# A change to a kernel

A Trainium2 kernel in Tile. Each change is traced through the code before it is run; then its result is given, and at the end why.

## The inputs

The reference program's inputs, by name, type and shape:

~~~text
x: float32 [8192, 32]
src: int32 [262144]
dst: int32 [262144]
edge_attr_32: float32 [262144, 32]
edge_attr_4: float32 [262144, 4]
edge_type_64: int32 [262144]
edge_weight: float32 [262144]
L0_gnn_weight: float32 [64, 32, 32]
L3_gnn_W1: float32 [32, 64]
L3_gnn_b1: float32 [64]
L3_gnn_W2: float32 [64, 256]
L3_gnn_b2: float32 [256]
L3_gnn_si_w0: float32 [8, 8]
L3_gnn_si_w1: float32 [8, 8]
~~~

## The kernel

This version passes the check below. Parts that the changes do not touch are left out, as marked.

~~~python
from contextlib import ExitStack
import numpy as np
import concourse.bacc as bacc
import concourse.bass as bass
import concourse.tile as tile
from concourse import mybir
from concourse._compat import with_exitstack
from concourse.bass_utils import run_bass_kernel_spmd
from concourse.masks import make_identity
FP = mybir.dt.float32
BF = mybir.dt.bfloat16
I32 = mybir.dt.int32
AF = mybir.ActivationFunctionType
OP = mybir.AluOpType
AX = mybir.AxisListType
PSUM = bass.MemoryType.PSUM
DRAM = bass.MemoryType.DRAM
P = 128
N = 8192
E = 262144
D = 32
R = 64
NB = N // P
# ... lines 24 to 27 left out
TT = E // P
GT = 8
GG = TT // GT
WS = N // GG
WT = 32
LC = 8
NC = E // P
TG = 4
# ... lines 36 to 38 left out
NG = NSLOT // GE
SG = 8
NSG = NG // SG
ST = SG * TG
NT = NSLOT // P
W = 40
BC = 16
CH = 64
CC = 512
NCC = P * D // CC
class Flow:
    def __init__(self, tc, engine, name):
        self.e, self.n, self.seen = engine, 0, {}
        self.sem = tc.alloc_semaphore(f"{name}_done")
    def after(self, *marks):
        for sem, n in filter(None, marks):
            if self.seen.get(id(sem), 0) < n:
                self.e.wait_ge(sem, n)
                self.seen[id(sem)] = n
        return self.e
    def mark(self, ins):
        ins.then_inc(self.sem, 1)
        self.n += 1
        self.seen_self = self.n
        return (self.sem, self.n)
class Landing:
    def __init__(self, tc, name):
        self.sem, self.n = tc.alloc_semaphore(name), 0
    def add(self, ins):
        ins.then_inc(self.sem, 16)
        self.n += 16
# ... lines 70 to 75 stand in the diff
    dram = ctx.enter_context(tc.tile_pool(name="fdram", bufs=1, space=DRAM))
    const = ctx.enter_context(tc.tile_pool(name="fconst", bufs=1))
# ... lines 78 to 123 stand in the diff
                v = v.rearrange("p (a b c) -> p a b c", b=shape[1], c=shape[2])
            elif len(shape) == 4:
                v = v.rearrange("p (a b c d) -> p a b c d", b=shape[1], c=shape[2], d=shape[3])
# ... lines 127 to 179 stand in the diff
                    c = (2 * k + h) * 512
# ... lines 181 to 234 stand in the diff
            lo, hi = 0, LC
            while 4 * (d0 + lo) + j < 0:
                lo += 1
            while 4 * (d0 + hi - 1) + j >= GG:
                hi -= 1
# ... lines 240 to 336 stand in the diff
    hs = cut(3, 512)
    si_s, sis = cut(P), cut(P)
    z = cut(NB, D)
    zx = cut(2, P)
    ef = cut(3, 2, 512)
    sh = cut(3, WT, 4)
    a0 = cut(2, WT, 16)
    vs = cut(WT, 8, 3)
    a1 = cut(WT, 8)
    vm = cut(2, WT, 3, 8)
    MW = 344
    NP, NO = 5, 5
    p = cut(NP, 4, MW)
    pr = cut(2, 4, 64)
    red = cut(2, 4, 8)
    oh = cut(NO, 4, P)
    r1 = cut(24)
    S.after(*free)
    V.after(*free)
    c_ld = Landing(tc, "ld_c")
    for q in range(4):
        c_ld.add(S.e.dma_start(w1_s[q * D:(q + 1) * D, :], w1))
    c_ld.add(S.e.dma_start(b1_s[0:64], b1))
    c_ld.add(S.e.dma_start(w2_s[0:65], w2))
    zm = V.mark(V.e.memset(si_s, 0.0))
    for k in range(3):
        hm = V.mark(V.e.memset(hs[64:65, k], 1.0))
    S.after(zm)
    for q in range(4):
        c_in = c_ld.add(S.e.dma_start(si_s[q * D:(q + 1) * D, q * D:(q + 1) * D], si))
    e_ld = [Landing(tc, f"ld_ef{k}") for k in range(3)]
# ... lines 368 to 374 stand in the diff
        S.after(ef_free[k], sh_free[k])
        e_in = e_ld[k].add(S.e.dma_start(ef[:, k], a["ea32"][:, 2 * s:2 * s + 2, :]))
        s_in = s_ld[k].add(S.e.dma_start(sh[:, k].rearrange("p t c -> p (t c)"),
# ... lines 378 to 384 stand in the diff
        u = s % 2
        V.after(b["s"])
        sm = V.mark(V.e.tensor_scalar(shv, shv, ALPHA, None, op0=OP.mult))
        V.after(landed, sm)
        xv = xg[:, k]
        v = xv[:, :, 8:].rearrange("p t (i m) -> p t i m", m=3)
        vmk = V.mark(V.e.tensor_tensor(vs, v, shv[:, :, None, 1:4].to_broadcast([P, WT, 8, 3]), op=OP.mult))
        V.e.tensor_tensor(a0[:, u, :, 0:8], xv[:, :, 0:8], shv[:, :, 0:1].to_broadcast([P, WT, 8]), op=OP.mult)
        V.e.tensor_tensor(vm[:, u].rearrange("p t m i -> p t i m"), v,
                          shv[:, :, None, 0:1].to_broadcast([P, WT, 8, 3]), op=OP.mult)
        V.after(vmk)
        rm = V.mark(V.e.tensor_reduce(a1, vs, AX.X, OP.add))
        V.after(rm)
        b["f"] = V.mark(V.e.tensor_scalar(a0[:, u, :, 8:16], a1, float(C110), None, op0=OP.mult))
    V.after(c_in)
    V.after(V.mark(V.e.tensor_scalar(sis, si_s, float(SI), None, op0=OP.mult)))
# ... lines 401 to 407 stand in the diff
    for j in range(NB // 4):
        xv = x_b[:, 4 * j:4 * j + 4, :].rearrange("p d f -> p (d f)")
        u = j % 2
        PE.after(zf[u])
        tm = PE.mark(PE.e.transpose(bank[:, 3 + u, 0:P], xv, ident))
        A.after(tm)
        am = A.mark(A.e.activation(zx[:, u], bank[:, 3 + u, 0:P], AF.Copy))
        PE.after(am, sv)
        pm = PE.mark(PE.e.matmul(bank[:, 5 + u, 0:P], zx[:, u], sis, start=True, stop=True))
        V.after(pm)
        zf[u] = zm = V.mark(V.e.tensor_add(z[:, 4 * j:4 * j + 4, :].rearrange("p d f -> p (d f)"),
                                           bank[:, 5 + u, 0:P], xv))
    PE.after(*zf)
    A.after(c_in, hm)
    h_free = zm
    w_free = [zm, zm]
    agg_free = [zm, zm]
    quad = {}
    w_mark = {}
    nxt = [0]
    done = 0
# ... lines 429 to 432 left out
    def hidden(q):
# ... lines 434 to 436 left out
        pm = PE.mark(PE.e.matmul(bank[0:64, 2, :], w1_s[r * D:(r + 1) * D, :],
# ... lines 438 to 445 left out
    for q in range(NQ + 4):
        if q + 1 < NQ:
            hidden(q + 1)
        if q < NQ:
            k, wp = w_bank()
            PE.after(quad[q]["h"], w_free[k])
            for t in range(4):
                ins = PE.e.matmul(wp[:, t, :], hs[0:65, q % 3, t * P:(t + 1) * P], w2_s[0:65], start=True, stop=True)
# ... lines 454 to 456 left out
        if 0 <= c < NQ:
            g = c // 2
            PE.after(quad[c + 2]["v"], agg_free[g % 2] if c % 2 == 0 else None)
            for t in range(4):
                ins = PE.e.matmul(bank[:, g % 2, 0:MW], oh[:, c % NO, t, :], p[:, c % NP, t, :],
                                  start=(c % 2 == 0 and t == 0), stop=(c % 2 == 1 and t == 3))
            quad[c]["a"] = PE.mark(ins)
        prev = (V.sem, V.n)
# ... lines 465 to 471 left out
        ins = None
        if 0 <= q - 2 < NQ:
            c = q - 2
            ins = V.e.tensor_tensor(p[:, c % NP, :, 320:344].rearrange("p t (o m) -> p t o m", m=3),
# ... lines 476 to 478 left out
        if 0 <= q - 1 < NQ:
            ins = V.e.tensor_reduce(red[:, (q - 1) % 2], pr[:, (q - 1) % 2].rearrange("p t (o i) -> p t o i", i=8),
                                    AX.X, OP.add)
        if q < NQ:
# ... lines 483 to 497 left out
            ins = one_hot(oh[:, q % NO], 4 * q, 4)
        if ins is not None:
# ... lines 500 to 504 left out
                if q % 8 == 7:
                    taken[batch[s]["xg"]] = d
            if 0 <= q - 2 < NQ and (q - 2) % 8 == 7:
                s = (q - 2) // 8
                sh_free[s % 3] = d
                if s + 3 < NS:
                    fetch(s + 3)
        c = q - 3
        if 0 <= c < NQ and c % 2 == 1:
            g = c // 2
            V.after(quad[c]["a"])
            V.e.tensor_reduce(win[:, g, 0:8], bank[:, g % 2, 0:128].rearrange("p (o k) -> p o k", k=16), AX.X, OP.add)
            rm = V.mark(V.e.tensor_reduce(r1, bank[:, g % 2, 128:320].rearrange("p (mo i) -> p mo i", i=8), AX.X, OP.add))
            V.after(rm)
            gm = V.mark(V.e.tensor_tensor(win[:, g, 8:].rearrange("p (o m) -> p o m", m=3),
                                          bank[:, g % 2, 320:344].rearrange("p (o m) -> p o m", m=3),
                                          r1.rearrange("p (m o) -> p o m", o=8), op=OP.add))
# ... lines 522 to 528 stand in the diff
    nc = tc.nc
    V, A, G, T = nc.vector, nc.scalar, nc.gpsimd, nc.tensor
    dram = ctx.enter_context(tc.tile_pool(name="dram", bufs=1, space=DRAM))
    const = ctx.enter_context(tc.tile_pool(name="const", bufs=1))
    recs = dram.tile([NSLOT, W], FP, name="recs")
    ytab = dram.tile([N * R, D], FP, name="ytab")
    xtabs = [dram.tile([N, D], FP, name=f"xtab{i}") for i in range(3)]
    parts = [dram.tile([NG, P, D], FP, name=f"parts{i}") for i in range(4)]
    ident = const.tile([P, P], FP, name="ident")
    make_identity(nc, ident)
    iota_n = const.tile([P, P], FP, name="iota_n")
    G.iota(iota_n, pattern=[[1, P]], base=0, channel_multiplier=0, allow_small_or_imprecise_dtypes=True)
    iota_p = const.tile([P, 1], FP, name="iota_p")
    G.iota(iota_p, pattern=[[0, 1]], base=0, channel_multiplier=1, allow_small_or_imprecise_dtypes=True)
    eps = const.tile([P, 1], FP, name="eps")
    V.memset(eps, EPS)
    ones_f = const.tile([P, P], FP, name="ones_f")
    V.memset(ones_f, 1.0)
    gsel = const.tile([P, 5, NB], FP, name="gsel")
    with ExitStack() as ph:
        big = ph.enter_context(tc.tile_pool(name="big", bufs=1))
        wk = ph.enter_context(tc.tile_pool(name="wk", bufs=2))
        rp = ph.enter_context(tc.tile_pool(name="rp", bufs=3))
        ps = ph.enter_context(tc.tile_pool(name="ps", bufs=1, space=PSUM))
# ... lines 553 to 561 left out
        V.tensor_scalar(bk_i, dst_i, 7, None, op0=OP.arith_shift_right)
        bk = big.tile([P, NC], BF, name="bk")
        V.tensor_copy(bk, bk_i)
        lo_i = big.tile([P, NC], I32, name="lo_i")
        V.tensor_scalar(lo_i, dst_i, 127, None, op0=OP.bitwise_and)
# ... lines 567 to 570 left out
        upper = big.tile([P, P], FP, name="upper")
        V.tensor_scalar(upper, iota_n, iota_p, None, op0=OP.is_gt)
# ... lines 573 to 585 left out
        T.matmul(nb_ps, cnt, ones_f, start=True, stop=True)
# ... lines 587 to 596 left out
        G.iota(gid, pattern=[[P, 5]], base=0, channel_multiplier=1, allow_small_or_imprecise_dtypes=True)
# ... lines 598 to 609 left out
        half = big.tile([P, NB, 2], FP, name="half")
        G.iota(half, pattern=[[2, NB], [0, 2]], base=0, channel_multiplier=0, allow_small_or_imprecise_dtypes=True)
        par_i = big.tile([P, 1], I32, name="par_i")
        G.iota(par_i, pattern=[[0, 1]], base=0, channel_multiplier=1)
        par_j = big.tile([P, 1], I32, name="par_j")
        V.tensor_scalar(par_j, par_i, 1, None, op0=OP.bitwise_and)
# ... lines 616 to 622 left out
        T.matmul(pre_ps, m2, pn, start=True, stop=True)
        pre = big.tile([P, 2], FP, name="pre")
# ... lines 625 to 635 left out
        V.tensor_scalar(s_(4), s_(3), float(GE), s_(2), op0=OP.mult, op1=OP.add)
# ... lines 637 to 640 left out
        G.iota(jv, pattern=[[1, half_ge]], base=0, channel_multiplier=0, allow_small_or_imprecise_dtypes=True)
        V.tensor_scalar(s_(7), par, float(half_ge), None, op0=OP.mult)
        jw = big.tile([P, half_ge], FP, name="jw")
        V.tensor_scalar(jw, jv, s_(7), None, op0=OP.add)
        used = big.tile([P, half_ge], FP, name="used")
        V.tensor_scalar(used, jw, s_(1), s_(6), op0=OP.is_lt, op1=OP.mult)
        ppos = big.tile([P, half_ge], I32, name="ppos")
        V.scalar_tensor_tensor(ppos, jw, s_(5), used, op0=OP.add, op1=OP.add)
# ... lines 649 to 657 left out
        G.iota(iota_b, pattern=[[1, NB], [0, BC]], base=0, channel_multiplier=0, allow_small_or_imprecise_dtypes=True)
        before = big.tile([P, BC, BC], BF, name="before")
        V.tensor_tensor(before, iota_n[:, :BC, None].to_broadcast([P, BC, BC]),
                        iota_n[:, None, :BC].to_broadcast([P, BC, BC]), op=OP.is_gt)
        w0_s = big.tile([D, R * D], FP, name="w0_s")
# ... lines 663 to 668 left out
            xT = wk.tile([D, P], FP, name="xT")
            A.activation(xT, tp, AF.Copy)
            yp = ps.tile([P, R * D], FP, name="py")
            for k in range(4):
                T.matmul(yp[:, k * 512:(k + 1) * 512], xT, w0_s[:, k * 512:(k + 1) * 512], start=True, stop=True)
            ys = wk.tile([P, R * D], FP, name="ys")
# ... lines 675 to 677 left out
        V.tensor_scalar(run, gstart, float(GE), None, op0=OP.mult)
# ... lines 679 to 686 left out
            rec = rp.tile([P, CH, W], FP, name="rec")
# ... lines 688 to 705 left out
                oh = wk.tile([P, NB, BC], BF, name="oh")
# ... lines 707 to 710 left out
                pp = ps.tile([P, 2, NB], FP, name="pp", bufs=2)
                T.matmul(pp[:, 0], upper_b, s, start=True, stop=True)
                T.matmul(pp[:, 1], ones_b, s, start=True, stop=True)
                base = wk.tile([P, NB], FP, name="base")
# ... lines 715 to 729 left out
    keep = ctx.enter_context(tc.tile_pool(name="keep", bufs=1))
# ... lines 731 to 736 left out
        G.indirect_dma_start(out=dest, out_offset=None, in_=table,
                             in_offset=bass.IndirectOffsetOnAxis(ap=idx, axis=0))
    def layer(l, table, x_in, x_out):
        with ExitStack() as ph:
            sb = ph.enter_context(tc.tile_pool(name=f"sb{l}", bufs=2))
            pst = ph.enter_context(tc.tile_pool(name=f"ps{l}", bufs=1, space=PSUM))
# ... lines 743 to 764 left out
                idx = sb.tile([P, ST], I32, name="idx", bufs=3)
                V.tensor_copy(idx, meta[:, ts, 1 if l == 0 else 0])
                xg = sb.tile([P, ST, D], FP, name="xg", bufs=3)
# ... lines 768 to 770 left out
                    msg = sb.tile([P, ST, D], FP, name="msg")
# ... lines 772 to 778 left out
                    oh = sb.tile([P, TG, P], FP, name="oh", bufs=4)
# ... lines 780 to 787 left out
        with ExitStack() as ph:
            sb = ph.enter_context(tc.tile_pool(name=f"ln{l}", bufs=2))
            pst = ph.enter_context(tc.tile_pool(name=f"lnps{l}", bufs=2, space=PSUM))
# ... lines 791 to 804 left out
                acc = pst.tile([NB, CC], FP, name="acc")
# ... lines 806 to 824 left out
                yc = sb.tile([NB, nn, D], FP, name="yc")
                V.tensor_sub(yc, y, st[:, 1, :, None].to_broadcast([NB, nn, D]))
                sq = sb.tile([NB, nn, D], FP, name="sq")
# ... lines 828 to 836 left out
    def edge_products(sb, pst, g, rc, xg, w1_s, b1_s, w2_s, hts):
# ... lines 838 to 847 left out
        vm = sb.tile([P, ST, 3, 8], FP, name="vm")
        V.tensor_tensor(vm.rearrange("p t m i -> p t (m i)").rearrange("p t (m i) -> p t i m", i=8), v,
                        sh[:, :, None, 0:1].to_broadcast([P, ST, 8, 3]), op=OP.mult)
        msg = sb.tile([P, ST, D], FP, name="msg")
# ... lines 852 to 892 left out
def gnn_kernel(ctx: ExitStack, tc, x, src, dst, ea32, ea4, et, ew, w0, w1, b1, w2, si, laid, out):
    nc = tc.nc
    keep = ctx.enter_context(tc.tile_pool(name="result", bufs=1))
    res, bad = in_order(tc, x, laid, w0, w1, b1, w2, si, keep)
    n_bad = nc.values_load(bad[0:1, 0:1], min_val=0, max_val=P)
    with tc.If(n_bad == 0) as fits:
        nc.sync.dma_start(out.rearrange("(d p) f -> p d f", p=P), res)
    with fits.Else():
        any_order(tc, x, src, dst, ea32, ea4, et, ew, w0, w1, b1, w2, si, out)
def kernel(**inputs):
    g = {k: np.asarray(v) for k, v in inputs.items()}
    w0 = g["L0_gnn_weight"].transpose(1, 0, 2).reshape(D, R * D)
    w2 = np.concatenate([g["L3_gnn_W2"], g["L3_gnn_b2"][None]]).reshape(65, 4, 8, 8)
    w2 = np.concatenate([
        w2[:, [0, 3]].transpose(0, 3, 1, 2).reshape(65, 128),
        w2[:, 1].transpose(0, 2, 1).reshape(65, 64),
        w2[:, 2].transpose(0, 2, 1).reshape(65, 64)], axis=1)
    si = np.zeros((D, D), g["L3_gnn_si_w0"].dtype)
    si[:8, :8] = g["L3_gnn_si_w0"]
    for m in range(3):
        si[8 + m::3, 8 + m::3] = g["L3_gnn_si_w1"]
    arrays = {
        "x": g["x"], "src": g["src"], "dst": g["dst"], "ea32": g["edge_attr_32"], "ea4": g["edge_attr_4"],
# ... lines 916 to 922 stand in the diff
    laid = {f"laid_{k}": np.ascontiguousarray(v) for k, v in laid.items()}
    nc = bacc.Bacc("TRN2", target_bir_lowering=False, num_devices=1)
    args = [nc.dram_tensor(k, v.shape, mybir.dt.from_np(v.dtype), kind="ExternalInput").ap()
            for k, v in arrays.items()]
    more = {k[5:]: nc.dram_tensor(k, v.shape, mybir.dt.from_np(v.dtype), kind="ExternalInput").ap()
            for k, v in laid.items()}
    out = nc.dram_tensor("out_x", (N, D), FP, kind="ExternalOutput").ap()
    with tile.TileContext(nc) as tc:
        gnn_kernel(tc, *args, more, out)
    r = run_bass_kernel_spmd(nc, [arrays | laid], core_ids=[0])
    return r.results[0]["out_x"]
~~~

## The check

Each version is built for the chip and then run in the instruction-level simulator with its race detector on. The run must end, and the outputs must be finite and agree with the reference within bounds. A version can fail by a data race, a semaphore race, a deadlock, NaN or inf, wrong values, a read of memory that it has not written, or a refusal by the build. The simulator fills memory that was never written with NaN and refuses most reads of bytes that still belong to an earlier tile. Tile gives a tile its slot at its first write; tiles of one tag take their slots in the order in which the code first writes them, while other ready work may be reordered; a deadlock over slots is found when the kernel is built.

## Change 1, to the kernel above

~~~diff
--- before.py
+++ after.py
@@ -70,6 +70,11 @@
         return (self.sem, self.n)
     def mark(self):
         return (self.sem, self.n)
+MS = 64
+RG = 4
+NU = N // 8
+CB = 256
+AW = 41200
 @with_exitstack
 def in_order(ctx: ExitStack, tc, x, a, w0, w1, b1, w2, si, keep):
     nc = tc.nc
@@ -78,46 +83,51 @@
     pool = ctx.enter_context(tc.tile_pool(name="fps", bufs=1, space=PSUM))
     m = {}
     m["ytab"] = dram.tile([N * R, D], FP, name="fytab")
-    m["xtabs"] = [dram.tile([N, D], FP, name=f"fxtab{i}") for i in range(3)]
+    m["xtab"] = dram.tile([N, D], FP, name="fxtab")
+    m["hist"] = dram.tile([8, GG + 4, 16], FP, name="fhist")
+    m["amat"] = dram.tile([P, NU * 512], FP, name="famat")
+    m["cmat"] = dram.tile([P, NU * 512], BF, name="fcmat")
     def sb(name, shape, dt=FP):
         m[name] = const.tile(shape, dt, name="f_" + name)
-    for name in ("x_a", "x_b"):
-        sb(name, [P, NB, D])
-    for name, dt in (("src", I32), ("row", I32), ("rel", FP), ("ew", FP)):
+    sb("x_b", [P, NB, D])
+    for name, dt in (("src", I32), ("row", I32), ("rel", FP)):
         sb(name, [P, TT], dt)
     sb("ident", [P, P])
     sb("shift", [P, 10 * WS])
     sb("iota_s", [P, P])
-    sb("eps", [P, 1])
-    sb("ones", [P, 1])
-    sb("ok", [P, 4])
-    sb("win", [P, GG, D])
-    sb("xg", [P, 4, WT, D])
+    sb("stack", [P, D])
+    sb("upper", [P, P])
+    sb("small", [P, 8])
     sb("lnf", [P, 3, LC * D])
     sb("lns", [P, 4, LC])
-    sb("arena", [P, 24 * 1024 - 512])
+    sb("arena", [P, AW])
     m["bank"] = pool.tile([P, 8, 512], FP, name="bank")
-    res = keep.tile([P, NB, D], FP, name="res")
+    res = keep.tile([P, NB, D], FP, name="x_a")
+    m["x_a"] = res
     bad = keep.tile([1, 1], I32, name="bad")
     with tc.tile_critical():
-        raw_layers(tc, x, a, w0, w1, b1, w2, si, m, res, bad)
+        raw_layers(tc, x, a, w0, w1, b1, w2, si, m, bad)
     return res, bad
-def raw_layers(tc, x, a, w0, w1, b1, w2, si, m, res, bad):
+def raw_layers(tc, x, a, w0, w1, b1, w2, si, m, bad):
     nc = tc.nc
     PE, V, A, G, S = (Flow(tc, e, n) for e, n in ((nc.tensor, "pe"), (nc.vector, "dve"), (nc.scalar, "act"),
                                                   (nc.gpsimd, "pool"), (nc.sync, "sp")))
     bank, arena = m["bank"], m["arena"]
-    x_a, x_b, src, row, rel, ew = (m[k] for k in ("x_a", "x_b", "src", "row", "rel", "ew"))
-    ident, shift, eps, ok, win, xg = (m[k] for k in ("ident", "shift", "eps", "ok", "win", "xg"))
-    ytab, xtabs = m["ytab"], m["xtabs"]
+    x_a, x_b, src, row, rel = (m[k] for k in ("x_a", "x_b", "src", "row", "rel"))
+    ident, shift, stack, small = (m[k] for k in ("ident", "shift", "stack", "small"))
+    iota_s = m["iota_s"]
+    ytab, xtab, hist, amat, cmat = (m[k] for k in ("ytab", "xtab", "hist", "amat", "cmat"))
     class Carve:
-        def __init__(self):
-            self.at = 0
-        def __call__(self, *shape, parts=P):
+        def __init__(self, at=0):
+            self.at = at
+        def __call__(self, *shape, dt=FP, parts=P):
             n = int(np.prod(shape))
-            v = arena[:parts, self.at:self.at + n]
-            self.at += n
-            assert self.at <= arena.shape[1], self.at
+            words = n if dt != BF else n // 2
+            v = arena[:parts, self.at:self.at + words]
+            if dt != FP:
+                v = v.bitcast(dt)
+            self.at += words
+            assert self.at <= AW, self.at
             if len(shape) == 2:
                 v = v.rearrange("p (a b) -> p a b", b=shape[1])
             elif len(shape) == 3:
@@ -127,53 +137,105 @@
             return v
     def load(q, sem, dest, source):
         return Landing(tc, sem).add(q.e.dma_start(dest, source))
+    def now(f):
+        return (f.sem, f.n)
+    def own(f, ins):
+        mk = f.mark(ins)
+        f.after(mk)
+        return mk
+    cut = Carve()
+    meta_l = cut(P, 32, dt=BF)
+    meta_k = cut(P, 32, dt=BF)
+    meta_w = cut(P, 32)
+    oh_l = cut(2, 16, P)
+    oh_k = cut(2, 16, 2, 64)
+    st_a = cut(2, 4, 2, 256)
+    st_c = cut(2, 4, 2, 256, dt=BF)
+    xg = cut(4, WT, D)
+    oh = cut(2, 16, P)
+    win = cut(GG, D)
+    end0 = cut.at
+    cut = Carve(8192)
+    rg = cut(64, MS, 3)
+    rgi = rg.rearrange("p a b c -> p (a b c)").bitcast(I32).rearrange("p (a b c) -> p a b c", b=MS, c=3)
+    oh_hi = Carve(8192)(512, 8, dt=BF)
+    oh_lo = Carve(8192 + 2048)(512, 16, dt=BF)
+    c8 = Carve(8192 + 2048 + 4096)(GG, 16, parts=8)
+    dg = Carve(8192 + 2048 + 4096 + 4096)
+    dg4, pre, idx, idx2 = dg(4, 64), dg(2, 64), dg(64, dt=I32), dg(64, dt=I32)
+    cut = Carve(8192 + 12288)
+    ys = cut(6, R * D)
+    xT = cut(NB // 4, P)
+    w0_s = cut(R * D)
+    digits = x_b.rearrange("p d f -> p (d f)")
+    hi_b = digits[:, 0:TT // 2].bitcast(BF)
+    lo_b = digits[:, TT // 2:TT].bitcast(BF)
+    tmp = Carve(end0)
+    iota = bank[:, 7, 0:P]
+    w_ps = bank[:, 7, P:P + 384]
     x_in = load(S, "ld_x", x_a, x.rearrange("(d p) f -> p d f", p=P))
-    cut = Carve()
-    w0_s = cut(R * D)
-    xT = cut(NB // 4, P)
-    ys = cut(2, 4, R * D)
-    tmp = [m["xg"].rearrange("p k t f -> p (k t f)")[:, k * TT:(k + 1) * TT].bitcast(I32) for k in range(2)]
-    base = m["win"].rearrange("p g f -> p (g f)")[:, 0:TT].rearrange("p (g t) -> p g t", t=GT)
     w_ld = Landing(tc, "ld_w0")
     for q in range(4):
         w_in = w_ld.add(A.e.dma_start(w0_s[q * D:(q + 1) * D, :], w0))
-    et_in = load(S, "ld_et", tmp[0], a["et"])
+    dsti = rel.bitcast(I32)
+    dst_in = load(S, "ld_dst", dsti, a["dst"])
+    row_in = load(S, "ld_et", row, a["et"])
     src_in = load(A, "ld_src", src, a["src"])
-    dst_in = load(S, "ld_dst", tmp[1], a["dst"])
-    ew_in = load(A, "ld_ew", ew, a["ew"])
-    iota = bank[:, 7, 0:P]
-    ids = m["shift"][:, 96:96 + P]
+    nxt = Carve(8192)(TT, dt=I32)
+    nxt_in = load(A, "ld_nxt", nxt, a["nxt"])
+    ids = shift[:, 96:96 + P]
     z0 = V.mark(V.e.memset(shift, 0.0))
-    g0 = G.mark(G.e.iota(m["iota_s"], pattern=[[1, P]], base=0, channel_multiplier=0,
+    g0 = G.mark(G.e.iota(iota_s, pattern=[[1, P]], base=0, channel_multiplier=0,
                          allow_small_or_imprecise_dtypes=True))
-    G.mark(G.e.memset(ident, 0.0))
-    G.after((G.sem, G.n))
+    own(G, G.e.memset(ident, 0.0))
     g1 = G.mark(G.e.affine_select(out=ident, in_=ident, compare_op=OP.not_equal, fill=1.0, base=0,
                                   pattern=[[-1, P]], channel_multiplier=1))
-    g2 = G.mark(G.e.iota(base, pattern=[[WS, GG], [0, GT]], base=-WS, channel_multiplier=0,
-                         allow_small_or_imprecise_dtypes=True))
+    base = Carve(8192 + 2048)(GG, GT, dt=I32)
+    g2 = G.mark(G.e.iota(base, pattern=[[WS, GG], [0, GT]], base=-WS, channel_multiplier=0))
+    upper = m["upper"]
+    own(G, G.e.memset(upper, 1.0))
+    g3 = G.mark(G.e.affine_select(out=upper, in_=upper, compare_op=OP.is_gt, fill=0.0, base=0,
+                                  pattern=[[1, P]], channel_multiplier=-1))
+    eps, ok = small[:, 0:1], small[:, 2:6]
     V.e.memset(eps, EPS)
-    V.e.memset(m["ones"], 1.0)
+    V.e.memset(small[:, 1:2], 1.0)
     V.after(g0)
-    V.e.tensor_copy(iota, m["iota_s"])
+    V.e.tensor_copy(iota, iota_s)
     V.after(g1, z0)
-    v_id = V.mark(V.e.tensor_copy(ids, ident))
+    V.e.tensor_copy(ids, ident)
+    for q in range(4):
+        V.e.tensor_copy(stack[q * D:(q + 1) * D, :], ident[q * D:(q + 1) * D, q * D:(q + 1) * D])
+    v_id = V.mark(V.e.memset(small[:, 6:8], 0.0))
     PE.after(x_in, g1)
     half = {}
     for j in range(NB // 4):
-        b = 6 + j % 2 if j % 2 == 0 else 5
+        b = 5 + j % 2
         PE.after(half.get(b))
         tm = PE.mark(PE.e.transpose(bank[:, b, 0:P], x_a[:, 4 * j:4 * j + 4, :].rearrange("p d f -> p (d f)"), ident))
         V.after(tm)
         half[b] = V.mark(V.e.tensor_copy(xT[:, j, :], bank[:, b, 0:P]))
-    xt_done = half[5]
-    y_ld = [[Landing(tc, f"st_y{k}{q}") for q in range(4)] for k in range(2)]
+    V.after(src_in, row_in)
+    r0 = own(V, V.e.scalar_tensor_tensor(row, src, float(R), row, op0=OP.mult, op1=OP.add))
+    V.after(dst_in, nxt_in, g2)
+    own(V, V.e.tensor_tensor(nxt, dsti, nxt, op=OP.is_gt))
+    V.e.tensor_reduce(ok[:, 2:3], nxt, AX.X, OP.max)
+    own(V, V.e.tensor_tensor(dsti, dsti, base.rearrange("p g t -> p (g t)"), op=OP.subtract))
+    own(V, V.e.tensor_scalar(nxt, dsti, 4, None, op0=OP.arith_shift_right))
+    own(V, V.e.tensor_scalar(base.rearrange("p g t -> p (g t)"), dsti, 15, None, op0=OP.bitwise_and))
+    V.e.tensor_copy(hi_b, nxt)
+    V.e.tensor_copy(lo_b, base.rearrange("p g t -> p (g t)"))
+    own(V, V.e.tensor_copy(rel, dsti))
+    V.e.tensor_reduce(ok[:, 0:1], rel, AX.X, OP.max)
+    own(V, V.e.tensor_reduce(ok[:, 1:2], rel, AX.X, OP.min))
+    y_ld = [Landing(tc, f"st_y{k}") for k in range(6)]
     PE.after(w_in, half[6], half[5])
     freed = [None] * 3
     n = 0
     for j in range(NB // 4):
-        for k in range(2):
-            for q in range(4):
+        for q in range(4):
+            u = (4 * j + q) % 6
+            ld = y_ld[u]
+            for k in range(2):
                 yp = bank[:, 2 * (n % 3):2 * (n % 3) + 2, :]
                 PE.after(freed[n % 3])
                 for h in range(2):
@@ -181,54 +243,62 @@
                     ins = PE.e.matmul(yp[:, h], xT[q * D:(q + 1) * D, j, :], w0_s[q * D:(q + 1) * D, c:c + 512],
                                       start=True, stop=True)
                 pm = PE.mark(ins)
-                o = ys[:, j % 2, q, k * 1024:(k + 1) * 1024]
-                yf = yp.rearrange("p h c -> p (h c)")
-                ld = y_ld[j % 2][q]
-                if q % 2:
-                    V.after(pm, ld.mark() if j > 1 else None)
-                    done = V.mark(V.e.tensor_copy(o, yf))
-                else:
-                    A.after(pm, ld.mark() if j > 1 else None)
-                    done = A.mark(A.e.activation(o, yf, AF.Copy))
+                Q = V if q % 2 else A
+                Q.after(pm, ld.mark() if ld.n else None)
+                o, yf = ys[:, u, k * 1024:(k + 1) * 1024], yp.rearrange("p h c -> p (h c)")
+                done = Q.mark(Q.e.tensor_copy(o, yf) if q % 2 else Q.e.activation(o, yf, AF.Copy))
                 freed[n % 3] = done
                 n += 1
-                if k == 1:
-                    d = 4 * j + q
-                    Q = S if q % 2 else A
-                    Q.after(done)
-                    ld.add(Q.e.dma_start(ytab[d * P * R:(d + 1) * P * R, :].rearrange("(p r) f -> p (r f)", p=P),
-                                         ys[:, j % 2, q, :]))
-    y_done = [ld.mark() for lds in y_ld for ld in lds]
-    V.after(src_in, et_in, dst_in, g2)
-    r0 = V.mark(V.e.scalar_tensor_tensor(row, src, float(R), tmp[0], op0=OP.mult, op1=OP.add))
-    V.after(V.mark(V.e.tensor_copy(rel, tmp[1])))
-    V.after(V.mark(V.e.tensor_sub(rel, rel, base.rearrange("p g t -> p (g t)"))))
-    V.e.tensor_reduce(ok[:, 0:1], rel, AX.X, OP.max)
-    V.after(V.mark(V.e.tensor_reduce(ok[:, 1:2], rel, AX.X, OP.min)))
-    V.after(V.mark(V.e.tensor_scalar(ok[:, 2:3], ok[:, 0:1], float(P - 1), None, op0=OP.is_gt)))
-    om = V.mark(V.e.tensor_scalar(ok[:, 3:4], ok[:, 1:2], 0.0, ok[:, 2:3], op0=OP.is_lt, op1=OP.max))
-    PE.after(om, *freed)
-    pm = PE.mark(PE.e.matmul(bank[0:1, 0, 0:1], ok[:, 3:4], m["ones"], start=True, stop=True))
-    V.after(pm)
-    setup = V.mark(V.e.tensor_copy(bad, bank[0:1, 0, 0:1]))
-    A.after(setup)
+            d = 4 * j + q
+            Q = S if q % 2 else A
+            Q.after(done)
+            ld.add(Q.e.dma_start(ytab[d * P * R:(d + 1) * P * R, :].rearrange("(p r) f -> p (r f)", p=P), ys[:, u, :]))
+    y_done = [ld.mark() for ld in y_ld]
     g_ld = [Landing(tc, f"gath{k}") for k in range(4)]
     state = {"n": 0}
     taken = [None] * 4
-    def gathers(table, idx, s):
+    def indirect(dest, table, ix):
+        return G.e.indirect_dma_start(out=dest, out_offset=None, in_=table,
+                                      in_offset=bass.IndirectOffsetOnAxis(ap=ix, axis=0))
+    def gathers(table, ix, s):
         k = state["n"] % 4
         state["n"] += 1
         G.after(taken[k])
         for t in range(WT):
-            G.e.indirect_dma_start(out=xg[:, k, t, :], out_offset=None, in_=table[:, :],
-                                   in_offset=bass.IndirectOffsetOnAxis(ap=idx[:, s * WT + t:s * WT + t + 1], axis=0)
-                                   ).then_inc(g_ld[k].sem, 16)
+            indirect(xg[:, k, t, :], table[:, :], ix[:, s * WT + t:s * WT + t + 1]).then_inc(g_ld[k].sem, 16)
         g_ld[k].n += 16 * WT
         return k, g_ld[k].mark()
     lnf, lns = m["lnf"], m["lns"]
-    x_st = [Landing(tc, f"st_x{l}") for l in range(3)]
+    x_st = Landing(tc, "st_x")
     ln_last = [None]
-    def normalize(l, c, acc, acc_free, wins, x_in, x_out):
+    def normalize(l, c, acc, pm, x_in, x_out, x3=None):
+        ds = slice(c * LC, (c + 1) * LC)
+        y, yc, sq = (lnf[:, k].rearrange("p (d f) -> p d f", f=D) for k in range(3))
+        V.after(pm, ln_last[0])
+        read = own(V, V.e.tensor_add(y, acc.rearrange("p (d f) -> p d f", f=D), x_in[:, ds, :]))
+        own(V, V.e.tensor_reduce(lns[:, 0], y, AX.X, OP.add))
+        own(V, V.e.tensor_scalar(lns[:, 1], lns[:, 0], 1.0 / D, None, op0=OP.mult))
+        vm = V.mark(V.e.tensor_sub(yc, y, lns[:, 1, :, None].to_broadcast([P, LC, D])))
+        A.after(vm)
+        V.after(A.mark(A.e.activation(sq, yc, AF.Square)))
+        A.after(V.mark(V.e.tensor_reduce(lns[:, 2], sq, AX.X, OP.add)))
+        V.after(A.mark(A.e.activation(lns[:, 0], lns[:, 2], AF.Sqrt, bias=eps, scale=1.0 / D)))
+        own(V, V.e.reciprocal(lns[:, 3], lns[:, 0]))
+        xo = x_out[:, ds, :]
+        ln_last[0] = V.mark(V.e.tensor_tensor(xo, yc, lns[:, 3, :, None].to_broadcast([P, LC, D]), op=OP.mult))
+        if x3 is not None:
+            r1, r2 = y, sq
+            V.after(ln_last[0])
+            own(V, V.e.tensor_copy(x3[:, ds, 0:D], xo))
+            own(V, V.e.tensor_sub(r1, xo, x3[:, ds, 0:D]))
+            own(V, V.e.tensor_copy(x3[:, ds, D:2 * D], r1))
+            own(V, V.e.tensor_sub(r2, r1, x3[:, ds, D:2 * D]))
+            ln_last[0] = V.mark(V.e.tensor_copy(x3[:, ds, 2 * D:], r2))
+        if l == 2:
+            S.after(ln_last[0])
+            x_st.add(S.e.dma_start(xtab.rearrange("(d p) f -> p d f", p=P)[:, ds, :], xo))
+        return read
+    def windows(c, acc, free):
         d0 = c * LC
         todo = []
         for j in [0, 1, 2, 3, -2, -1, 4]:
@@ -240,97 +310,290 @@
             if lo < hi:
                 todo.append((j, lo, hi))
         wv = win.rearrange("p (d j) f -> p d j f", j=4)
-        PE.after(acc_free, wins)
+        PE.after(*free)
         for n, (j, lo, hi) in enumerate(todo):
             g0 = 4 * (d0 + lo) + j
             ins = PE.e.matmul(acc[:, lo * D:hi * D].rearrange("p (d f) -> p d f", f=D),
                               shift[:, P - WS * j:2 * P - WS * j], wv[:, g0 // 4:g0 // 4 + hi - lo, g0 % 4, :],
                               start=(n == 0), stop=(n == len(todo) - 1))
-        pm = PE.mark(ins)
-        ds = slice(d0, d0 + LC)
-        y, yc, sq = (lnf[:, k].rearrange("p (d f) -> p d f", f=D) for k in range(3))
-        V.after(pm, ln_last[0])
-        read = V.mark(V.e.tensor_add(y, acc.rearrange("p (d f) -> p d f", f=D), x_in[:, ds, :]))
-        V.after(read)
-        V.after(V.mark(V.e.tensor_reduce(lns[:, 0], y, AX.X, OP.add)))
-        V.after(V.mark(V.e.tensor_scalar(lns[:, 1], lns[:, 0], 1.0 / D, None, op0=OP.mult)))
-        vm = V.mark(V.e.tensor_sub(yc, y, lns[:, 1, :, None].to_broadcast([P, LC, D])))
-        A.after(vm)
-        am = A.mark(A.e.activation(sq, yc, AF.Square))
-        V.after(am)
-        vm = V.mark(V.e.tensor_reduce(lns[:, 2], sq, AX.X, OP.add))
-        A.after(vm)
-        am = A.mark(A.e.activation(lns[:, 0], lns[:, 2], AF.Sqrt, bias=eps, scale=1.0 / D))
-        V.after(am)
-        V.after(V.mark(V.e.reciprocal(lns[:, 3], lns[:, 0])))
-        ln_last[0] = V.mark(V.e.tensor_tensor(x_out[:, ds, :], yc, lns[:, 3, :, None].to_broadcast([P, LC, D]),
-                                              op=OP.mult))
-        if l < 3:
-            S.after(ln_last[0])
-            x_st[l].add(S.e.dma_start(xtabs[l].rearrange("(d p) f -> p d f", p=P)[:, ds, :], x_out[:, ds, :]))
-        return read
+        return PE.mark(ins)
     def ready(c):
         return min(GG, 4 * (LC * (c + 1) - 1) + 5)
-    NS = TT // WT
-    cut = Carve()
-    oh = cut(2, WT, P)
-    msg = cut(2, WT, D)
-    oh_free = [None, None]
-    agg_free = [setup, setup]
-    acc_free = [setup, setup]
-    last_acc = 0
     def one_hot(o, t, n):
         return V.e.tensor_tensor(o, iota[:, None, :].to_broadcast([P, n, P]),
                                  rel[:, t:t + n, None].to_broadcast([P, n, P]), op=OP.is_equal)
-    for l, (table, x_in, x_out) in enumerate(((ytab, x_a, x_b), (xtabs[0], x_b, x_a), (xtabs[1], x_a, x_b))):
-        if l == 0:
-            G.after(setup, *y_done)
-            V.after(*y_done)
-        else:
-            G.after(x_st[l - 1].mark())
-        if l == 1:
-            V.after(ew_in)
-        done = 0
-        per = 512 // D
-        for s in range(NS):
-            k, landed = gathers(table, row if l == 0 else src, s)
-            o = s % 2
-            V.after(oh_free[o])
-            for t in range(0, WT, 16):
-                om = one_hot(oh[:, o, t:t + 16], s * WT + t, 16)
-            om = V.mark(om)
-            mv = xg[:, k]
-            if l == 1:
-                V.after(landed)
-                mv = msg[:, o]
-                taken[k] = om = V.mark(V.e.tensor_tensor(
-                    mv, xg[:, k], ew[:, s * WT:(s + 1) * WT, None].to_broadcast([P, WT, D]), op=OP.mult))
-            else:
-                PE.after(landed)
-            PE.after(om)
-            for t in range(WT):
-                g = (s * WT + t) // GT
+    v_set = now(V)
+    def count():
+        z = tmp(64, parts=8)
+        zm = V.mark(V.e.memset(z, 0.0))
+        S.after(zm)
+        h_ld = Landing(tc, "st_hist")
+        for g in (0, GG + 2):
+            h_ld.add(S.e.dma_start(hist[:, g:g + 2, :], z[:, 0:32].rearrange("p (g c) -> p g c", c=16)))
+        free, oh_done = None, None
+        for c in range(4):
+            ts = slice(512 * c, 512 * (c + 1))
+            V.after(oh_done)
+            V.e.tensor_tensor(oh_hi, iota[:, None, 0:8].to_broadcast([P, 512, 8]),
+                              hi_b[:, ts, None].to_broadcast([P, 512, 8]), op=OP.is_equal)
+            vm = V.mark(V.e.tensor_tensor(oh_lo, iota[:, None, 0:16].to_broadcast([P, 512, 16]),
+                                          lo_b[:, ts, None].to_broadcast([P, 512, 16]), op=OP.is_equal))
+            PE.after(vm, free, *freed)
+            for t in range(512):
+                g = t // GT
+                ins = PE.e.matmul(bank[0:8, 3 + g // 32, (g % 32) * 16:(g % 32) * 16 + 16], oh_hi[:, t, :], oh_lo[:, t, :],
+                                  start=(t % GT == 0), stop=(t % GT == GT - 1))
+            oh_done = PE.mark(ins)
+            A.after(oh_done)
+            free = A.mark(A.e.activation(c8[:, 64 * c:64 * (c + 1), :].rearrange("p (b g) c -> p b (g c)", b=2),
+                                         bank[0:8, 3:5, :], AF.Copy))
+        S.after(free)
+        hm = h_ld.add(S.e.dma_start(hist[:, 2:GG + 2, :], c8))
+        return hm
+    def begins(hm):
+        S.after(hm)
+        d_ld = Landing(tc, "ld_deg")
+        for i in range(4):
+            for h in range(2):
+                v = hist[2 * (3 - i) + h, i:i + GG, :].rearrange("(p b) c -> p b c", b=2)
+                dm = d_ld.add(S.e.dma_start(dg4[:, i, :].rearrange("p (b h c) -> p b h c", h=2, c=16)[:, :, h, :], v))
+        V.after(dm)
+        own(V, V.e.tensor_add(dg4[:, 0:2, :], dg4[:, 0:2, :], dg4[:, 2:4, :]))
+        own(V, V.e.tensor_add(dg4[:, 2, :], dg4[:, 0, :], dg4[:, 1, :]))
+        deg = dg4[:, 2, :]
+        own(V, V.e.tensor_copy(pre[:, 0, :], deg))
+        k = 1
+        f = 0
+        while k < 64:
+            V.e.tensor_copy(pre[:, 1 - f, 0:k], pre[:, f, 0:k])
+            own(V, V.e.tensor_add(pre[:, 1 - f, k:], pre[:, f, k:], pre[:, f, 0:64 - k]))
+            k *= 2
+            f = 1 - f
+        vm = own(V, V.e.tensor_sub(pre[:, 1 - f, :], pre[:, f, :], deg))
+        PE.after(vm, g3)
+        pm = PE.mark(PE.e.matmul(bank[:, 3, 0:1], upper, pre[:, f, 63:64], start=True, stop=True))
+        V.after(pm)
+        own(V, V.e.tensor_copy(small[:, 7:8], bank[:, 3, 0:1]))
+        own(V, V.e.tensor_scalar(idx, pre[:, 1 - f, :], small[:, 7:8], None, op0=OP.add))
+        own(V, V.e.tensor_scalar(idx2, idx, RG - 1, None, op0=OP.bitwise_and))
+        own(V, V.e.tensor_scalar(idx, idx, RG.bit_length() - 1, None, op0=OP.arith_shift_right))
+        im = own(V, V.e.tensor_tensor(pre[:, f, :], idx2, deg, op=OP.add))
+        own(V, V.e.tensor_reduce(ok[:, 3:4], pre[:, f, :], AX.X, OP.max))
+        own(V, V.e.tensor_scalar(ok[:, 0:1], ok[:, 0:1], float(P - 1), None, op0=OP.is_gt))
+        own(V, V.e.tensor_scalar(ok[:, 1:2], ok[:, 1:2], 0.0, ok[:, 0:1], op0=OP.is_lt, op1=OP.max))
+        own(V, V.e.tensor_scalar(ok[:, 2:3], ok[:, 2:3], 0.0, ok[:, 1:2], op0=OP.is_gt, op1=OP.max))
+        om = V.mark(V.e.tensor_scalar(ok[:, 3:4], ok[:, 3:4], float(MS), ok[:, 2:3], op0=OP.is_gt, op1=OP.max))
+        PE.after(om)
+        pm = PE.mark(PE.e.matmul(bank[0:1, 4, 0:1], ok[:, 3:4], small[:, 1:2], start=True, stop=True))
+        V.after(pm)
+        own(V, V.e.tensor_copy(bad, bank[0:1, 4, 0:1]))
+        return im
+    def records(im):
+        node = tmp(64)
+        nm = G.mark(G.e.iota(node, pattern=[[1, 64]], base=0, channel_multiplier=64,
+                             allow_small_or_imprecise_dtypes=True))
+        G.after(im)
+        r_ld = Landing(tc, "ld_rec")
+        for k in range(64):
+            rm = r_ld.add(indirect(rg[:, k].rearrange("p s f -> p (s f)"), a["rec"], idx[:, k:k + 1]))
+        return nm, node, rm
+    def slots(nm, node, rm):
+        V.after(nm, rm)
+        keyi, key = rgi[:, :, :, 1], rg[:, :, :, 1]
+        srci, srcf = rgi[:, :, :, 0], rg[:, :, :, 0]
+        hold = Carve(4096)(64, MS)
+        holdi = hold.rearrange("p a b -> p (a b)").bitcast(I32).rearrange("p (a b) -> p a b", b=MS)
+        own(V, V.e.tensor_copy(key, keyi))
+        V.e.tensor_scalar(holdi, srci, 7, None, op0=OP.arith_shift_right)
+        own(V, V.e.tensor_tensor(key, key, node[:, :, None].to_broadcast([P, 64, MS]), op=OP.subtract))
+        own(V, V.e.tensor_scalar(key, key, 0.0, 1000.0, op0=OP.not_equal, op1=OP.mult))
+        own(V, V.e.tensor_scalar(srci, srci, 127, None, op0=OP.bitwise_and))
+        V.e.tensor_copy(srcf, srci)
+        own(V, V.e.tensor_copy(hold, holdi))
+        vm = V.mark(V.e.tensor_tensor(key, key, hold, op=OP.add))
+        PE.after(vm)
+        free = [None] * 4
+        n = 0
+        for f, dest in ((0, meta_l), (1, meta_k), (2, meta_w)):
+            for k4 in range(8):
+                b = n % 4
+                n += 1
+                PE.after(free[b])
+                for k in range(4):
+                    kp = 4 * k4 + k
+                    ins = PE.e.transpose(bank[:, 3 + b, k * P:(k + 1) * P],
+                                         rg[:, 2 * kp:2 * kp + 2, :, f].rearrange("p h s -> p (h s)"), ident)
+                pm = PE.mark(ins)
+                A.after(pm)
+                free[b] = A.mark(A.e.activation(dest[:, :, 4 * k4:4 * k4 + 4].rearrange("p n k -> p k n"),
+                                                bank[:, 3 + b, :].rearrange("p (k n) -> p k n", n=P), AF.Copy))
+        return now(A)
+    oh_used = [None, None]
+    bank_free = [None, None]
+    st_ld = [Landing(tc, f"st_m{k}") for k in range(2)]
+    w_up = [None]
+    units = [0]
+    def matrices(i):
+        b, pp, k0 = i % 2, i // 2, 16 * (i % 2)
+        WB = 24
+        if i % WB == 0:
+            n = min(WB * 16, CB * 16 - i * 16)
+            own(V, V.e.tensor_copy(w_ps[:, 0:n], meta_w.rearrange("p n k -> p (n k)")[:, i * 16:i * 16 + n]))
+        V.after(oh_used[b])
+        own(V, V.e.tensor_tensor(oh_k[:, b, :, 0, :], iota[:, None, 0:64].to_broadcast([P, 16, 64]),
+                                 meta_k[:, pp, k0:k0 + 16, None].to_broadcast([P, 16, 64]), op=OP.is_equal))
+        V.e.tensor_tensor(oh_l[:, b], iota[:, None, :].to_broadcast([P, 16, P]),
+                          meta_l[:, pp, k0:k0 + 16, None].to_broadcast([P, 16, P]), op=OP.is_equal)
+        wo = (i % WB) * 16
+        vm = V.mark(V.e.tensor_tensor(oh_k[:, b, :, 1, :], oh_k[:, b, :, 0, :],
+                                      w_ps[:, wo:wo + 16, None].to_broadcast([P, 16, 64]), op=OP.mult))
+        PE.after(vm)
+        for q in range(4):
+            bk = 3 + 2 * (units[0] % 2)
+            PE.after(bank_free[units[0] % 2])
+            for j in range(4):
+                for h in range(2):
+                    hs_ = slice(64 * h, 64 * h + 64)
+                    ins = PE.e.matmul(bank[:, bk + h, :].rearrange("p (c s j) -> p c s j", s=64, j=4)[:, :, :, j],
+                                      oh_l[hs_, b, 4 * q + j, :], oh_k[hs_, b, 4 * q + j], start=True, stop=True)
+            pm = PE.mark(ins)
+            A.after(pm, st_ld[b].mark() if q == 0 and st_ld[b].n else None)
+            A.e.activation(st_c[:, b, q], bank[:, bk:bk + 2, 0:256], AF.Copy)
+            bank_free[units[0] % 2] = am = A.mark(A.e.activation(st_a[:, b, q], bank[:, bk:bk + 2, 256:512], AF.Copy))
+            units[0] += 1
+        oh_used[b] = pm
+        S.after(am)
+        st_ld[b].add(S.e.dma_start(amat[:, 2048 * i:2048 * (i + 1)], st_a[:, b].rearrange("p u h c -> p (u h c)")))
+        st_ld[b].add(S.e.dma_start(cmat[:, 2048 * i:2048 * (i + 1)], st_c[:, b].rearrange("p u h c -> p (u h c)")))
+    NS = TT // WT
+    oh_free = [None, None]
+    agg_free = [freed[0], freed[0]]
+    acc_free = [None]
+    G.after(r0, *y_done)
+    V.after(*y_done)
+    PE.after(*freed)
+    FIRST = 8
+    made = 0
+    done = 0
+    per = 512 // D
+    for s in range(NS):
+        if s == 0:
+            hm = count()
+        if s == 1:
+            im = begins(hm)
+        if s == 4:
+            nm, node, rm = records(im)
+        if s == 5:
+            am = slots(nm, node, rm)
+            V.after(am)
+        k, landed = gathers(ytab, row, s)
+        g0 = s * WT // GT
+        for h in range(2):
+            V.after(oh_free[h])
+            om = V.mark(one_hot(oh[:, h], s * WT + 16 * h, 16))
+            PE.after(landed, om)
+            for t in range(16):
+                g = (s * WT + 16 * h + t) // GT
                 bk = (g // per) % 2
                 if t % GT == 0 and g % per == 0:
                     PE.after(agg_free[bk])
                 c = g % per
-                ins = PE.e.matmul(bank[:, bk, c * D:(c + 1) * D], oh[:, o, t, :], mv[:, t, :],
+                ins = PE.e.matmul(bank[:, bk, c * D:(c + 1) * D], oh[:, h, t, :], xg[:, k, 16 * h + t, :],
                                   start=(t % GT == 0), stop=(t % GT == GT - 1))
-            oh_free[o] = pm = PE.mark(ins)
-            if l != 1:
-                taken[k] = pm
-            g += 1
-            if g % per == 0:
-                A.after(pm)
-                agg_free[bk] = am = A.mark(A.e.activation(win[:, g - per:g, :].rearrange("p g f -> p (g f)"),
-                                                          bank[:, bk, :], AF.Copy))
-                while done < NB // LC and ready(done) <= g:
-                    ac = 2 + last_acc % 2
-                    last_acc += 1
-                    acc_free[ac - 2] = normalize(l, done, bank[:, ac, 0:LC * D], acc_free[ac - 2], am, x_in, x_out)
-                    done += 1
+            oh_free[h] = pm = PE.mark(ins)
+        taken[k] = pm
+        g += 1
+        if g % per == 0:
+            A.after(pm)
+            agg_free[bk] = am = A.mark(A.e.activation(win[:, g - per:g, :].rearrange("p g f -> p (g f)"),
+                                                      bank[:, bk, :], AF.Copy))
+            while done < NB // LC and ready(done) <= g:
+                pm = windows(done, bank[:, 2, 0:LC * D], (acc_free[0], am))
+                acc_free[0] = normalize(0, done, bank[:, 2, 0:LC * D], pm, x_a, x_b)
+                done += 1
+        if s >= FIRST:
+            upto = min(CB, (s - FIRST + 1) * CB // (NS - FIRST - 1))
+            while made < upto:
+                matrices(made)
+                made += 1
+    stored = [ld.mark() for ld in st_ld]
     cut = Carve()
-    free = [oh_free[0], oh_free[1], ln_last[0]]
+    buf = [cut(16384), cut(16384)]
+    x3 = cut(NB, 3 * D, dt=BF)
+    sums = cut(2, 512)
+    end = (now(PE), now(V), now(A), *stored)
+    S.after(*end)
+    V.after(now(PE), now(A))
+    A.after(now(PE), now(V))
+    buf_free = [None, None]
+    m_ld = [Landing(tc, f"ld_m{k}") for k in range(2)]
+    seq = [(1, c) for c in range(32)] + [(2, c) for c in range(16)]
+    land = {}
+    def bring(n):
+        if n < len(seq):
+            l, c = seq[n]
+            b = n % 2
+            S.after(buf_free[b])
+            if l == 1:
+                land[n] = m_ld[b].add(S.e.dma_start(buf[b], amat[:, c * 16384:(c + 1) * 16384]))
+            else:
+                land[n] = m_ld[b].add(S.e.dma_start(buf[b].bitcast(BF), cmat[:, c * 32768:(c + 1) * 32768]))
+    bring(0)
+    bring(1)
+    PE.after(ln_last[0])
+    sum_bank = [None, None]
+    sum_free = [None, None]
+    out_free = [None, None]
+    pend = None
+    outs = [0]
+    def turn(l, c, n, am):
+        nb = 2 if l == 1 else 4
+        kk = 128 if l == 1 else 96
+        o = outs[0] % 2
+        d0 = c * nb % LC
+        PE.after(am, out_free[o] if d0 == 0 else None)
+        for d in range(nb):
+            ins = PE.e.matmul(bank[:, 2 + o, (d0 + d) * D:(d0 + d + 1) * D], sums[0:kk, n % 2, d * P:(d + 1) * P],
+                              stack[0:kk, :], start=True, stop=True)
+        sum_free[n % 2] = pm = PE.mark(ins)
+        if d0 + nb == LC:
+            out_free[o] = normalize(l, c * nb // LC, bank[:, 2 + o, 0:LC * D], pm, x_b if l == 1 else x_a,
+                                    x_a if l == 1 else x_b, x3 if l == 1 else None)
+            outs[0] += 1
+    for n, (l, c) in enumerate(seq):
+        b = n % 2
+        nn = 256 if l == 1 else 512
+        if n == 32:
+            turn(*pend)
+            pend = None
+            PE.after(ln_last[0])
+        PE.after(land[n], sum_bank[b])
+        mv = (buf[b] if l == 1 else buf[b].bitcast(BF)).rearrange("p (u h s j) -> p s u h j", h=2, s=64, j=4)
+        for s in range(64):
+            if l == 1:
+                q = s % 4
+                ins = PE.e.matmul(bank[q * D:(q + 1) * D, b, 0:256].rearrange("p (u h j) -> p u h j", h=2, j=4),
+                                  x_b[:, s, :], mv[:, s], start=(s < 4), stop=(s >= 60), tile_position=(0, q * D))
+            else:
+                ins = PE.e.matmul(bank[0:96, b, 0:512].rearrange("p (u h j) -> p u h j", h=2, j=4),
+                                  x3[:, s, :], mv[:, s], start=(s == 0), stop=(s == 63))
+        buf_free[b] = pm = PE.mark(ins)
+        bring(n + 2)
+        kk = 128 if l == 1 else 96
+        A.after(pm, sum_free[b])
+        sum_bank[b] = am = A.mark(A.e.activation(
+            sums[0:kk, b, 0:nn].rearrange("p (u j h) -> p u h j", h=2, j=4),
+            bank[0:kk, b, 0:nn].rearrange("p (u h j) -> p u h j", h=2, j=4), AF.Copy))
+        if pend:
+            turn(*pend)
+        pend = (l, c, n, am)
+    turn(*pend)
+    cut = Carve()
+    xg = cut(4, WT, D)
+    win = cut(GG, D)
+    free = [now(PE), now(V), now(A)]
+    taken[:] = [None] * 4
+    G.after(*free)
     w1_s = cut(64)
     b1_s = cut(1)
     w2_s = cut(256)
@@ -368,7 +631,7 @@
     s_ld = [Landing(tc, f"ld_sh{k}") for k in range(3)]
     ef_free, sh_free = [None] * 3, [None] * 3
     NQ = TT // 4
-    G.after(x_st[2].mark())
+    G.after(x_st.mark())
     batch = {}
     def fetch(s):
         k = s % 3
@@ -378,7 +641,7 @@
                                          a["ea4"][:, 4 * s * WT:4 * (s + 1) * WT]))
         batch[s] = dict(e=e_in, s=s_in)
     def factors(s):
-        k, landed = gathers(xtabs[2], src, s)
+        k, landed = gathers(xtab, src, s)
         b = batch[s]
         b["xg"] = k
         shv = sh[:, s % 3]
@@ -401,7 +664,7 @@
     fetch(0)
     fetch(1)
     fetch(2)
-    PE.after(*free, *agg_free)
+    PE.after(*free)
     A.after(*free)
     sv = (V.sem, V.n)
     zf = [None, None]
@@ -522,7 +785,8 @@
             agg_free[g % 2] = gm
             while done < NB // LC and ready(done) <= g + 1:
                 k, wp = w_bank()
-                w_free[k] = normalize(3, done, bank[:, 3 + 2 * k, 0:LC * D], w_free[k], gm, z, res)
+                acc = bank[:, 3 + 2 * k, 0:LC * D]
+                w_free[k] = normalize(3, done, acc, windows(done, acc, (w_free[k], gm)), z, x_a)
                 done += 1
 @with_exitstack
 def any_order(ctx: ExitStack, tc, x, src, dst, ea32, ea4, et, ew, w0, w1, b1, w2, si, out):
@@ -916,7 +1180,11 @@
         "et": g["edge_type_64"], "ew": g["edge_weight"], "w0": w0, "w1": g["L3_gnn_W1"],
         "b1": g["L3_gnn_b1"].reshape(64, 1), "w2": w2, "si": si,
     }
-    laid = {k: arrays[k].reshape(TT, P).T for k in ("src", "dst", "et", "ew")}
+    laid = {k: arrays[k].reshape(TT, P).T for k in ("src", "dst", "et")}
+    laid["nxt"] = np.append(arrays["dst"][1:], arrays["dst"][-1:]).reshape(TT, P).T
+    rec = np.stack([arrays["src"], arrays["dst"], arrays["ew"].view(np.int32)], axis=1)
+    rec = np.concatenate([rec, np.full((MS, 3), -1, np.int32)]).view(np.float32).reshape(-1, RG * 3)
+    laid["rec"] = np.concatenate([rec[k:k + E // RG + 1] for k in range(MS // RG)], axis=1)
     laid["ea4"] = arrays["ea4"].reshape(TT, P, 4).transpose(1, 0, 2).reshape(P, TT * 4)
     laid["ea32"] = arrays["ea32"].reshape(P, 4, 512, D).transpose(1, 3, 0, 2).reshape(P, P, 512)
     arrays = {f"in_{k}": np.ascontiguousarray(v) for k, v in arrays.items()}
~~~

### Trace

1. Hunks in order.
- Constants `MS`, `RG`, `NU`, `CB`, `AW = 41200`.
- DRAM tiles `xtab`, `hist`, `amat`, `cmat`; SBUF tiles `stack`, `upper`, `small`; `win` and `xg` move into `arena`; `res` doubles as `x_a`; `Carve` gains `at` and `dt`.
- Setup: arena layout, `iota`/`w_ps` in bank 7, `nxt` and `base` at words 8192 and 10240, integer work on `dsti`, `hi_b`, `lo_b`, `ok`.
- Y loop: six `ys` slots, banks 0 to 5, `y_ld`.
- `normalize` split from `windows`.
- `count`, `begins`, `records`, `slots`, `matrices` in banks 3 to 7; layers 1 and 2 by `buf`, `x3`, `sums`, `turn`.
- Renames to `x_st`, `xtab`; `agg_free` wait dropped; layer 3 writes `x_a`; host arrays `nxt`, `rec`.

2. SBUF space. Arena 41200×4 = 164800. `x_b` 8192, `src`/`row`/`rel` 24576, `ident` 512, `shift` (WS = 8192/256 = 32, 320 words) 1280, `iota_s` 512, `stack` 128, `upper` 512, `small` 32, `lnf` 3072, `lns` 128, `res` 8192, `bad` one padded row of 32. Sum 211968 against about 212,800: it fits by about 800 bytes if padding is 32 bytes per partition.

3. Carves. First cut: 2048+2048+4096 = 8192; `oh_l` to 12288, `oh_k` to 16384, `st_a` to 20480, `st_c` to 22528, `xg` to 26624, `oh` to 30720, `win` to 38912 = `end0`. `ys` runs 20480 to 32768, `xT` to 34816, `w0_s` to 36864. Second phase: 32768+3072+1024 = 36864. All stay under 41200. `ys` overlaps `xg` and `oh`; `G.after(r0, *y_done)` and `V.after(*y_done)` order those. `win` overlaps `xT` and `w0_s`; its A write follows `pm`, a later PE mark.

4. Setup neighbours on V. Does anything overwrite what an unmarked instruction reads? `V.e.tensor_reduce(ok[:, 2:3], nxt, ...)` is followed by an `own` on `dsti`, then the shift into `nxt`; the wait on that later V mark stands between. `hi_b`, `lo_b` copies are followed by `own(V, ... tensor_copy(rel, dsti))`, so `oh_hi`, which covers `nxt`, is written after them. The queue of VectorE is strict FIFO by the Trainium skill, "PSUM — Partial Sum Buffer".

5. Y loop. The order is now q outer, k inner. For j=0, q=0: n=0 goes to banks 0,1 and n=1 to banks 2,3, both from row tile 0; q=1: n=2 banks 4,5, n=3 banks 0,1 after `freed[0]`. Different row tiles never share a bank without a copy between. Slot u=(4j+q)%6 keeps the parity of q; reuse waits `ld.mark()`. The store waits `done` of k=1 on the engine that also made k=0.

6. `count`. PE writes banks 3,4 on partitions 0:8 after `free` and `*freed`. Groups of 8 matmuls run one after another at disjoint columns; each `start` clears bits only after the previous group is closed. `hist` rows 0:2 and 258:260 are zeroed from `z`, rows 2:258 come from `c8`; `hm` = 48 covers all three DMAs.

7. `begins`. `dg4` at 18432 lies past `c8` (14336 to 18432). `dm` = 128 covers eight loads. PE writes bank 3 after `vm`; is A's last read of banks 3,4 done? `free` → S → `hm` → loads → `dm` → V → `vm`: yes. In the prefix loop the unmarked copy is covered by the following `own`.

8. `records`. `rg` is 8192 to 20480 and covers `oh_hi`, `oh_lo`, `c8`, and also `dg4`, `pre` (18688), `idx` (18816 to 18880), `idx2` (18880 to 18944). Each `rg[:, k]` is 64×3 = 192 words, at 8192+192k.
- `dg4`: (18432−8192)/192 = 53.3, so k=53.
- `pre`: 10496/192 = 54.67; `pre` runs to 18816, so k=54 and k=55.
- `idx`: 10624/192 = 55.33, so k=55, words 18752 to 18944, covers all of `idx` and `idx2`.

9. Is `pre` still read after the mark G waits on? `G.after(im)` waits for `im = own(V, ... tensor_tensor(pre[:, f, :], idx2, deg ...))`. The next V line, `tensor_reduce(ok[:, 3:4], pre[:, f, :], AX.X, OP.max)`, reads `pre` after `im`. After six doublings f = 0, so it reads 18688 to 18752, inside `rg[:, 54]` (18560 to 18752). G's other waits before s=4, apart from those on its own marks in the setup, are `r0`, `y_done`, and `taken[k]`, which is None for s = 0 to 3; the wait on `taken[0]` comes in `gathers` after `records`. No wait puts that V read before the DMA write of k=54. This is an unordered read and write.

10. Does the gather overwrite its own indices? The loop issues `indirect(rg[:, k]..., a["rec"], idx[:, k:k + 1])` for k = 0 to 63 with no wait between. DMA k=55 writes 18752 to 18944. DMAs 56 to 63 read `idx[:, 56]` to `idx[:, 63]`, words 18872 to 18879, as offsets, and DMAs 0 to 55 read the earlier words. The Trainium skill, "DMA: Bandwidth & Descriptors", states that DMAs on one queue are not ordered except by the completion semaphore, and `r_ld` is waited only once, as `rm`, in `slots`. The write of k=55 is therefore unordered with the index reads of the other gathers on every schedule. If the write lands first, the offsets become record words (src, dst or float bits of a weight), which could index beyond `rec`; the conflict between accesses is already present when DMA 54 or 55 is issued, ahead of that.

11. `slots`. `hold` sits in `meta_w` (4096 to 8192); its last read is `vm`, and A writes `meta_w` only after PE marks that follow `vm`. Bank 4 was read by V for `bad` under `own`, before `vm`. The read of `srci` into `holdi` is covered by two later `own` waits before `srci` is masked.

12. `matrices`. `oh_l`, `oh_k` and `st_a` overwrite `rg` after `V.after(am)`. The h=0 and h=1 row tiles write banks `bk` and `bk + 1`, separate banks. `w_ps` is rewritten after `vm` of the previous call with no V wait on it at i=24; whether a one_hot mark intervenes does not add a wait, so this is a later write-after-read candidate on one engine. For i=255, `pp` = 127, in range.

13. Layers 1 and 2. `buf` loads wait `end`, which includes `stored`. The four column tiles of bank b lie in four quadrants, each with its own `start`. `sums` reuse waits `sum_free[b]`; `x3` is waited at n=32 through `ln_last[0]`. None of this is reached before step 8's code.

14. Weighing. The build probably fits by step 2, with some risk from the integer operands and the small margin. The first fault met is in `records` at s=4: the gathers into `rg[:, 54]` and `rg[:, 55]` write over `pre`, `idx` and `idx2` with nothing ordering them against V's reduce or against the index reads of the other gathers. It exists on every schedule, so a data race is expected; an out-of-bounds gather from corrupted indices ranks second.

Verdict before the run: it fails with a data race (chance of passing: 3 in 100).

### Result

The version failed with a data race.

~~~text
RaceCondition: Single-core race (core 0)
WRITE(f_arena_83) without proper synchronization with prior op READ(f_arena_83) which is DVE instruction #134, but this WRITE is only synchronized with DVE instructions through #133. The current op is SDMA packets on SWDGE queue 0 (qPoolDynamic) engines 0,1,2,3,4,5,6,7,8,9,10,11,12,13,14,15 (#182 on engine 0).
Prior Instruction I-3312 : DVE TensorReduce wait:S[dve_done]>=111 out=[dt.float32@f_small_80_set+5:[[8, 128], [1, 1]]] in=[dt.float32@f_arena_83_set+18688:[[41200, 128], [1, 64]]] op=AluOpType.max axis=AxisListType.X  update:S[dve_done]++1
Current Instruction I-3897 :  PL DMACopy out=[dt.float32@f_arena_83_set+18560:[[41200, 128], [1, 192]]] in=[dt.float32@laid_rec_set:[[192, 65537], [1, 192]], dt.int32@f_arena_83_set+18870:[[41200, 128], [1, 1]], R[Pool_last_index_3895]] queue=qPoolDynamic mode=Copy oob_is_err=True cce_op=AluOpType.bypass single_packet=False ant_dge_precooked=False  update:S[ld_rec]+=16
~~~

## Why change 1 failed

Another version passed the same check. Against the failing version:

~~~diff
--- before.py
+++ after.py
@@ -161,7 +161,7 @@
     oh_hi = Carve(8192)(512, 8, dt=BF)
     oh_lo = Carve(8192 + 2048)(512, 16, dt=BF)
     c8 = Carve(8192 + 2048 + 4096)(GG, 16, parts=8)
-    dg = Carve(8192 + 2048 + 4096 + 4096)
+    dg = Carve(8192 + 12288)
     dg4, pre, idx, idx2 = dg(4, 64), dg(2, 64), dg(64, dt=I32), dg(64, dt=I32)
     cut = Carve(8192 + 12288)
     ys = cut(6, R * D)
@@ -351,7 +351,7 @@
         hm = h_ld.add(S.e.dma_start(hist[:, 2:GG + 2, :], c8))
         return hm
     def begins(hm):
-        S.after(hm)
+        S.after(hm, *y_done)
         d_ld = Landing(tc, "ld_deg")
         for i in range(4):
             for h in range(2):
@@ -438,6 +438,7 @@
         WB = 24
         if i % WB == 0:
             n = min(WB * 16, CB * 16 - i * 16)
+            V.after(now(V))
             own(V, V.e.tensor_copy(w_ps[:, 0:n], meta_w.rearrange("p n k -> p (n k)")[:, i * 16:i * 16 + n]))
         V.after(oh_used[b])
         own(V, V.e.tensor_tensor(oh_k[:, b, :, 0, :], iota[:, None, 0:64].to_broadcast([P, 16, 64]),
@@ -1183,7 +1184,7 @@
     laid = {k: arrays[k].reshape(TT, P).T for k in ("src", "dst", "et")}
     laid["nxt"] = np.append(arrays["dst"][1:], arrays["dst"][-1:]).reshape(TT, P).T
     rec = np.stack([arrays["src"], arrays["dst"], arrays["ew"].view(np.int32)], axis=1)
-    rec = np.concatenate([rec, np.full((MS, 3), -1, np.int32)]).view(np.float32).reshape(-1, RG * 3)
+    rec = np.concatenate([rec, np.tile(np.array([0, N, 0], np.int32), (MS, 1))]).view(np.float32).reshape(-1, RG * 3)
     laid["rec"] = np.concatenate([rec[k:k + E // RG + 1] for k in range(MS // RG)], axis=1)
     laid["ea4"] = arrays["ea4"].reshape(TT, P, 4).transpose(1, 0, 2).reshape(P, TT * 4)
     laid["ea32"] = arrays["ea32"].reshape(P, 4, 512, D).transpose(1, 3, 0, 2).reshape(P, P, 512)
~~~

`dg = Carve(8192 + 2048 + 4096 + 4096)` puts `pre` at words 18688 to 18816 and `idx` at 18816 to 18880, inside `rg` (8192 to 20480). `records` waits only `G.after(im)`. The next DVE line, `tensor_reduce(ok[:, 3:4], pre[:, f, :], AX.X, OP.max)`, is I-3312 and reads 64 words from 18688 (f = 0). I-3897 is gather k=54: it writes 192 words from 8192+54×192 = 18560 and takes its index at 18816+54 = 18870. It is synchronized through #133, likely `im`; the reduce is #134. The message shows the rule at work: a write needs a wait or a barrier covering every earlier read of those bytes by another engine.

`dg = Carve(8192 + 12288)` moves the four buffers to 20480 to 20992, past `rg`. This is a cure: the overlap is gone. The new place lies in `ys`, and `S.after(hm, *y_done)` puts the `dg4` loads behind the `ys` stores. The same move removes the second fault, gather 55 (18752 to 18944) overwriting `idx`, so the passing version lacks it.

A chip would be exposed too (not run). The reported pair is unordered, though 54 gathers are issued first. The index overwrite is likely the worse: the Trainium skill, "DMA: Bandwidth & Descriptors", says only the completion semaphore orders two DMAs, so gathers 56 to 63 could take record words as offsets.

The trace in hindsight. Steps 8 and 9 decided it: they placed `pre` at 18688 inside `rg[:, 54]` (18560 to 18752) and found the reduce unordered after `im`, the pair the message names. One count in step 8 is wrong: "so k=53" for `dg4`; it runs 18432 to 18688 and spans k=53 and k=54. The sum 211968 in step 2 is right but rested on a guess about padding; the build went through, which settles that doubt and the one on integer operands. The index overwrite of step 10 and the `w_ps` doubt of step 12 lie past the point where the run stopped: not run.

To carry over. When buffers are carved by hand at explicit offsets in one arena, compute each word range, and for each gather destination check that it does not cover its own index buffer and that its wait comes after the last read of every buffer it overlaps, not after the mark that produced the indices.
